# A change to a kernel

A Trainium2 kernel in raw Bass. Each change is traced through the code before it is run; then its result is given, and at the end why.

## The inputs

From the reference program:

~~~python
kernel_name = 'mk_conv_preact_d4_conv_nchw64_r2_d1e8b8'
~~~

The reference program's inputs, by name, type and shape:

~~~text
x: float32 [32, 32, 32, 32]
L0_conv_Wg: float32 [32, 8]
L0_conv_bg: float32 [8]
L0_conv_Wexp: float32 [8, 32, 32, 3, 3]
L0_conv_bexp: float32 [8, 32]
L1_conv_w_route: float32 [4, 32]
L1_conv_b_route: float32 [4]
L1_conv_w_experts: float32 [4, 32, 32, 3, 3]
L2_conv_codebook: float32 [512, 32]
L3_conv_w_grid: float32 [18, 32]
L3_conv_b_grid: float32 [18]
L3_conv_w_conv: float32 [32, 32, 3, 3]
~~~

## The kernel

This version passes the check below. Parts that the changes do not touch are left out, as marked.

~~~python
from contextlib import ExitStack
import numpy as np
import concourse.bass as bass
from concourse import mybir
ALU = mybir.AluOpType
ACT = mybir.ActivationFunctionType
AX = mybir.AxisListType
F32 = mybir.dt.float32
U32 = mybir.dt.uint32
B, C, H, W = 32, 32, 32, 32
PIX = H * W
IMG = 4
GROUPS = B // IMG
P = IMG * C
PS = 8
NV = H // PS + 1
PATCHES = NV * NV
WIN = PS + 2
G0 = NV * PS + 2
WROW = WIN * WIN
CUT = PS * WIN
E0 = 8
# ... lines 23 to 25 left out
TAPS = 9
# ... lines 27 to 29 left out
KC = NBLK // XB
XW = BLK + 1
SET = IMG
HALVES = 2
HELD = 4
TURNED = 3
DENSE = 3
STRUNG = HALVES * DENSE
FETCHED = TAPS - STRUNG
TENTS = 3
SPREADS = 4
# ... lines 41 to 48 left out
CODES = 512
# ... lines 50 to 55 left out
EXPERT = 3 * C * 3 * C
PICK = EXPERT // 2
ITEMS = PATCHES * IMG
SLICES = 3
XS = IMG * NV * CUT
# ... lines 61 to 72 stand in the diff
    ctx = ExitStack()
    with ctx:
        def sb(name, shape, dt=F32):
            return ctx.enter_context(nc.sbuf_tensor(name, shape, dt))
        def bank(name):
            return ctx.enter_context(nc.psum_tensor(name, [128, 512], F32))
        def sem(name):
            return ctx.enter_context(nc.semaphore(name))
        ident = sb("ident_sb", [128, 128])
        spread = sb("spread", [2 * E0, 2, C])
        ones = sb("ones_sb", [128, 128])
        rank = sb("rank_sb", [ITEMS, E0])
        grid = sb("grid_sb", [128, 2, TILES * TAPS])
        wg = sb("wg_sb", [C, E0])
        bg = sb("bg_sb", [ITEMS, E0])
# ... lines 88 to 90 left out
        cb2 = sb("cb2", [128, CODES])
        negone = sb("negone", [C, 1])
# ... lines 93 to 97 left out
        kept = sb("kept", [128, KEPT, PIX])
# ... lines 99 to 104 left out
        arena = sb("arena", [128, 2 * SLICE + IMG * KC * XW * 2 * C])
        slice0 = sb("slice0", [128, SLICE])
        slices = [slice0[:], arena[:, 0:SLICE], arena[:, SLICE:2 * SLICE]]
        xs0 = [a[0:3 * C, 0:XS].rearrange("p (i n s) -> p i n s", i=IMG, s=CUT) for a in slices]
        w0 = [a[0:3 * C, XS:].rearrange("p (n i d o) -> p n i d o", i=IMG, d=3, o=C) for a in slices]
        win = arena[:, 0:PATCHES * WROW].rearrange("p (n s) -> p n s", s=WROW)
        pairs = sb("pairs", [128, IMG, EIGHTH, 2, C])
        zrow = arena[0:96, PICK:PICK + ZCUTS * 128].rearrange("p (m n) -> p m n", m=ZCUTS)
        raw = arena[:, 2 * SLICE:].rearrange("p (k i n) -> p k i n", k=KC, i=IMG)
        wsum = sb("wsum", [128, PATCHES])
        feat = sb("feat", [ITEMS, C])
        feat_t = sb("feat_t", [C, ITEMS])
# ... lines 117 to 123 stand in the diff
        yc = yc_sb[:]
        yb = arena[:, SLICE:SLICE + NV * ROWN]
        xp1 = sb("xp1", [128, G1 * G1])
        sm1 = sb("sm1", [128, 4, IMG, E1])
# ... lines 128 to 132 left out
        code = sb("code", [128, HEAVY, IMG, 8], U32)
        words = sb("words", [128, HEAVY, IMG, C])
        q2 = arena[:, SLICE + NV * ROWN:SLICE + NV * ROWN + PIX]
        pos = sb("pos", [128, 2, IMG, TILES * TAPS])
        near = sb("near", [128, 2, IMG, TILES, STRUNG, XW])
        block = sb("block", [128, IMG * TILES, STRUNG])
        rowsum_sb = sb("rowsum", [128, G0, NV])
        rowsum = rowsum_sb[:]
        z = sb("z", [128, TILES, IMG, STRUNG])
        lent = sb("lent", [128, SPREADS * STRUNG * 128 + 2 * IMG * KC * XW * C])
        zs = lent[:, 0:SPREADS * STRUNG * 128].rearrange("p (u n) -> p u n", u=SPREADS)
# ... lines 144 to 147 left out
        place = sb("place", [128, IMG * TILES * FETCHED])
        corner = sb("corner", [128, 2, IMG * TILES * FETCHED], U32)
        fetched = sb("fetched", [128, FETCHES, FETCHED, CORNERS, C])
        weighted = sb("weighted", [128, TURNED, CORNERS, FETCHED, C])
# ... lines 152 to 161 stand in the diff
        cbsq = fin[0:C, 0:CODES]
        P0, P1, P2, P3, P4, P5, P6, PT = [bank(f"bank{n}") for n in range(8)]
# ... lines 164 to 169 stand in the diff
        win_dram = nc.dram_tensor("windows", [IMG, C * PATCHES, WROW], F32).ap()
        sum_dram = nc.dram_tensor("window_means", [IMG, C * PATCHES], F32).ap()
        y_dram = nc.dram_tensor("y_patches", [IMG, C * PATCHES, PS * PS], F32).ap()
        z_dram = [nc.dram_tensor(f"z_rows_{h}", [TILES * IMG, STRUNG * 128], F32).ap() for h in range(2)]
        pairs_dram = [nc.dram_tensor(f"row_pairs_{h}", [IMG * TY * TX, 2 * C], F32).ap() for h in range(2)]
        loaded = sem("loaded")
        loaded_later = sem("loaded_later")
        zeroed = sem("zeroed")
        sq_ready = sem("sq_ready")
        norms_ready = sem("norms_ready")
        x_loaded = [sem(f"x_loaded{n}") for n in range(KEPT)]
        var_ready = sem("var_ready")
        sd_ready = sem("sd_ready")
        win_ready = sem("win_ready")
        win_out = [sem(f"win_out{i}") for i in range(IMG)]
        sliced = [sem(f"sliced{n}") for n in range(SLICES)]
# ... lines 186 to 194 stand in the diff
        feat_turned = sem("feat_turned")
        feat_sb = sem("feat_sb")
        logit_ready = sem("logit_ready")
        diff_ready = sem("diff_ready")
        exp_ready = sem("exp_ready")
        route_ready = sem("route_ready")
        route_t = sem("route_t")
# ... lines 202 to 204 left out
        conv0_done = sem("conv0_done")
# ... lines 206 to 259 left out
        engines = ctx.enter_context(nc.Block())
# ... lines 261 to 276 left out
        def added_by_pool(J):
# ... lines 278 to 280 left out
            name = [name for name, (lo, hi) in PLACE.items() if lo <= reached < hi][0]
# ... lines 282 to 285 left out
        def by_pool(J):
            return POOL_SUMS[J + 1]
        def by_dve(J):
            return J + 1 - POOL_SUMS[J + 1]
# ... lines 290 to 295 stand in the diff
                return max(4 * g - 3, 0)
            return 4 * g + n + (1 if g < GROUPS - 1 else 0)
        @engines.sync
        def _(sp):
            for dst, src in (
                (ident[:], A["ident"]), (spread[:, 0, :], A["gate_of"]),
                (ones[:], A["ones"]), (rank[:], A["first_rank"]), (grid[:], A["grid"]),
                (bg[:], A["bg"].partition_broadcast(ITEMS)), (wg[:], A["Wg"]),
                (row_at[:], A["row_at"]), (column_at[:], A["column_at"].partition_broadcast(128)),
            ):
                sp.dma_start(dst, src).then_inc(loaded, 16)
            sp.wait_ge(zeroed, 1)
            sp.dma_start(spread[0:E0, 1, :], A["bexp"]).then_inc(loaded, 16)
            for i in range(IMG):
                r = slice(C * i, C * (i + 1))
                sp.dma_start(wgrid[r, 2 * TAPS * i:2 * TAPS * (i + 1)], A["w_grid"]).then_inc(loaded, 16)
            def store(b, h):
                sp.wait_ge(fin_ready, 2 * b + h + 1)
                sp.dma_start(A["out"][P * b:P * (b + 1), 512 * h:512 * (h + 1)],
                             fin[:, 512 * h:512 * (h + 1)]).then_inc(stored[h], 16)
            def spread_rows(N):
# ... lines 317 to 323 left out
                src = z_dram[b % 2]
                sp.dma_start(zs[:, N % SPREADS, :],
                             bass.AP(src.tensor, src.offset + STRUNG * 128 * n, [[0, 128], [1, STRUNG * 128]])
                             ).then_inc(spread_in[N % SPREADS], 16)
            def load_picture(b):
# ... lines 329 to 333 left out
                src = pairs_dram[b % 2]
                for q in range(XB):
                    for k in range(KC):
                        x = BLK * (XB * k + q) + 1
                        sp.dma_start(raw[H * q:H * (q + 1), k],
                                     bass.AP(src.tensor, src.offset + 2 * C * (IMG * TX + x),
                                             [[IMG * TX * 2 * C, H], [TX * 2 * C, IMG], [1, XW * 2 * C]])
                                     ).then_inc(picture_loaded[q], 16)
            def pair_top(b):
                dst = pairs_dram[b % 2]
                for i in range(IMG):
                    sp.dma_start(bass.AP(dst.tensor, dst.offset + 2 * C * (TX * i + 1) + C,
# ... lines 346 to 358 left out
                sp.wait_ge(wsum_ready, k + 1)
                sp.dma_start(sum_dram.rearrange("i (c n) -> (i c) n", c=C), wsum[:]).then_inc(wsum_out, 16)
            def features_in(k):
                sp.wait_ge(wsum_out, 16 * (k + 1))
# ... lines 363 to 372 stand in the diff
            def store_weights(k, h):
                sp.wait_ge(w_picked[h], 16 * k)
                sp.dma_start(w_dram[:, h, :], picked).then_inc(w_out, 16)
            def stack_rows(g):
                sp.wait_ge(xn1_ready, g + 1)
                for i in range(IMG):
# ... lines 379 to 394 stand in the diff
                    a = win_dram[i].rearrange("(p c) s -> c p s", c=C)[:, NV * v:NV * (v + 1)]
# ... lines 396 to 405 stand in the diff
                    for J in halves_at(g, name, first, end):
                        half(J)
                full = MOST * C // PATCHES
                def y_out_rows(part, rows, n0, n1):
# ... lines 410 to 418 left out
                        sp.wait_ge(y_out[i], 16 * (2 * g + part + 1))
                        sp.dma_start(yb[C * i + c0:C * i + c1, :],
                                     y_dram[i].rearrange("(c n) s -> c (n s)", c=C)[c0:c1]).then_inc(y_in, 16)
                at("row0", 0, 3)
# ... lines 423 to 432 stand in the diff
                y_out_rows(0, NV - 1, 0, MOST)
                if k:
                    features_in(k)
                y_in_rows(0, 0, full)
# ... lines 437 to 456 left out
                if k:
                    load_slice(k, 0)
                at("norm3")
                if k:
                    load_slice(k, 1)
# ... lines 462 to 465 left out
                at("near", 1)
                if g == 0:
                    for N in range(SPREADS + 1):
                        spread_rows(N)
# ... lines 470 to 477 stand in the diff
                half(J)
            store(GROUPS - 1, 1)
            for h in range(2):
                sp.wait_ge(stored[h], 16 * GROUPS)
        @engines.gpsimd
        def _(pool):
            pool.wait_ge(zeroed, 1)
            for i in range(IMG):
                r = slice(C * i, C * (i + 1))
                pool.dma_start(wroute[r, i, :], A["w_route"]).then_inc(loaded_later, 16)
            pool.dma_start(wmix[:], A["w_mix"]).then_inc(loaded_later, 16)
            pool.dma_start(broute[:], A["b_route"].partition_broadcast(128)).then_inc(loaded_later, 16)
            pool.dma_start(cb2[0:C, :], A["codebook_t"]).then_inc(loaded_later, 16)
            pool.dma_start(bgrid[:], A["b_grid"].partition_broadcast(128)).then_inc(loaded_later, 16)
            for r in range(3):
                pool.dma_start(wc[:, r, :], A["w_conv"][PARTK * r:PARTK * (r + 1), :]).then_inc(loaded_later, 16)
            def pick_weights(k, h):
                pool.wait_ge(expert_ready, k + 1)
                if h > 0:
                    pool.wait_ge(w_out, 16 * (2 * k - 1))
                if h == 0:
# ... lines 499 to 519 stand in the diff
                for x in (0, TX - 1):
                    pool.dma_start(bass.AP(dst.tensor, dst.offset + 2 * C * x,
                                           [[IMG * TX * 2 * C, TY], [TX * 2 * C, IMG], [1, 2 * C]]),
                                   fetched[0:TY, 0].rearrange("p k q c -> p (k q c)")[:, 0:IMG * 2 * C].rearrange(
                                       "p (i n) -> p i n", i=IMG)).then_inc(edges_out[h], 16)
                for y, a in ((0, 0), (TY - 1, 1)):
                    pool.dma_start(bass.AP(dst.tensor, dst.offset + 2 * C * (IMG * TX * y + 1) + C * a,
# ... lines 527 to 529 left out
            def fetch(N, k):
# ... lines 531 to 544 left out
                pool.indirect_dma_start(fetched[:, N % FETCHES, k].rearrange("p q c -> p (q c)"), None,
                                        pairs_dram[b % 2],
                                        bass.IndirectOffsetOnAxis(ap=corner[:, b % 2, at:at + 1], axis=0)
                                        ).then_inc(fetched_in[N % FETCHES], 16)
            def windows(k):
                pool.wait_ge(xn0_ready, k + 1)
                if k > 0:
                    pool.wait_ge(conv0_done, NV * k)
# ... lines 553 to 555 left out
                for v in range(NV):
                    a = grid0[:, PS * v:PS * v + WIN, :]
                    m = pool.tensor_copy(win[:, NV * v:NV * (v + 1), :].rearrange("p n (r q) -> p n r q", q=WIN),
                                         bass.AP(a.tensor, a.offset, [a.ap[0], [PS, NV], [G0, WIN], [1, WIN]]))
                m.then_inc(win_ready, 1)
            def look_up(g, t, i):
# ... lines 562 to 565 left out
                pool.indirect_dma_start(words[:, T % HEAVY, i, :], None, A["codebook"],
                                        bass.IndirectOffsetOnAxis(ap=code[:, T % HEAVY, i, 0:1], axis=0)
                                        ).then_inc(words_in[T % HEAVY], 16)
            def subtract(g):
# ... lines 570 to 572 left out
                shape = [128, IMG * TILES, STRUNG, XW]
                e = near[:, g % 2].rearrange("p i t d x -> p (i t) d x")
                v = pos[:, 0].rearrange("p i (t k) -> p (i t) k", k=TAPS)[:, :, 0:STRUNG].unsqueeze(3)
# ... lines 576 to 578 left out
            def add_columns(J):
                N, d = divmod(J, HALVES)
                y = strip[:, J % HELD]
# ... lines 582 to 590 left out
            def half(J):
                N, d = divmod(J, HALVES)
                if d == 1:
                    fetch(N + FETCHES, 0)
                if J > 0 and added_by_pool(J - 1):
                    add_columns(J - 1)
                if d == 1:
# ... lines 598 to 605 stand in the diff
                k = g + 1 if g + 1 < GROUPS else None
                def at(name, first=0, end=None):
                    for J in halves_at(g, name, first, end):
                        half(J)
# ... lines 610 to 638 left out
        def _(act):
            def load_x(k):
                if k >= KEPT:
                    act.wait_ge(fin_ready, 2 * (k - KEPT + 1))
                act.dma_start(kept[:, k % KEPT, :], A["x"][P * k:P * (k + 1), :]).then_inc(x_loaded[k % KEPT], 16)
# ... lines 644 to 646 left out
            def copy_result(k):
# ... lines 648 to 651 left out
                act.copy(fin[:, 128 * t:128 * (t + 1)], PO).then_inc(result_sb, 1)
            def copy_samples(N):
                act.wait_ge(samp_turned, N + 1)
                act.copy(samp_t[:, N % SET], PT[0:PARTK, 0:384].rearrange("p (r n) -> p r n", r=3)).then_inc(samp_sb, 1)
            def make_tent(N, piece):
# ... lines 657 to 662 left out
                if piece < KC:
                    w = tent[:, N % TENTS].rearrange("p c d n -> p c (d n)")
                    act.activation(w[:, piece], zs[:, N % SPREADS, :], ACT.Abs, bias=row_at[:, piece:piece + 1])
                else:
                    act.drain()
                    w = tent[:, N % TENTS].rearrange("p c d n -> p (c d n)")
                    act.activation(w, w, ACT.Relu, bias=1.0, scale=-1.0).then_inc(tent_ready, 1)
            def order_picture(b, i):
# ... lines 671 to 677 left out
                act.copy(picture[:, b % 2, i].rearrange("p k (c x) -> p k c x", c=C),
                         raw[:, :, i].rearrange("p k (x y c) -> p k y c x", x=XW, y=2)[:, :, 0]).then_inc(picture_ready, 1)
            def half(J):
# ... lines 681 to 685 left out
                if d == 0 and N % GROUP_TILES >= GROUP_TILES - IMG:
                    order_picture(N // GROUP_TILES + 1, N % GROUP_TILES - GROUP_TILES + IMG)
                if d == 0:
                    make_tent(N + 2, 0)
# ... lines 690 to 711 stand in the diff
            def front(g):
                k = g + 1 if g + 1 < GROUPS else None
                def at(name, first=0, end=None):
                    for J in halves_at(g, name, first, end):
                        half(J)
                if k and k >= KEPT:
                    load_x(k)
# ... lines 719 to 737 left out
                def stage(t, i):
# ... lines 739 to 741 left out
                    act.copy(xs2[2 * C * (i % 2):2 * C * (i % 2) + C, i // 2, :], xn2[C * i:C * (i + 1), 128 * t:128 * (t + 1)]).then_inc(staged2, 1)
# ... lines 743 to 757 left out
                for m in range(FLATS):
                    act.wait_ge(cells_t, FLATS * g + m + 1)
                    n = slice(4 * (m % 2), 4 * (m % 2) + 4)
                    act.copy(pairs[:, :, n, m // 2], CELLS[m % 2][:, :].rearrange("p (n i c) -> p i n c", n=4, i=IMG)
# ... lines 762 to 767 left out
                dst = pairs_dram[g % 2]
                for r in range(4):
                    act.dma_start(bass.AP(dst.tensor, dst.offset + 2 * C * (IMG * TX + EIGHTH * r + 1),
# ... lines 771 to 775 left out
                act.copy(zrow, P0[0:96, 0:ZCUTS * 128].rearrange("p (m n) -> p m n", m=ZCUTS)).then_inc(rows_sb, 1)
# ... lines 777 to 785 left out
                at("near", 1)
                if g == 0:
                    for i in range(IMG):
                        order_picture(0, i)
# ... lines 790 to 807 stand in the diff
                half(J)
            copy_samples(ALL - 2)
            copy_samples(ALL - 1)
            copy_result(ALL // SET - 1)
        @engines.vector
        def _(dve):
            def x_of(g):
                return kept[:, g % KEPT, :]
            def stat(src, h):
                dve.bn_stats(stats[:, h, :], src[:, h * 512:(h + 1) * 512])
            def norm(g, n, src, dst):
                for h in range(2):
                    if n == 0 or (n > 1 and h > 0):
                        stat(src, h)
# ... lines 822 to 834 left out
                return dve.tensor_scalar(dst, src if len(dst.shape) == 2 else src.rearrange("p (h w) -> p h w", w=W),
# ... lines 836 to 843 left out
            def prepare():
                for t in (xp1[:], xs2[:], cb2[C:2 * C, :], cb2[2 * C:, :], xn2_sb[:, PIX:]):
                    dve.memset(t, 0.0)
                dve.drain()
# ... lines 848 to 860 stand in the diff
            def half(J):
                N, d = divmod(J, HALVES)
                b, n = divmod(N, GROUP_TILES)
                t, i = divmod(n, IMG)
# ... lines 865 to 867 left out
                if J >= HELD:
                    if added_by_pool(J - HELD):
                        dve.wait_ge(summed, by_pool(J - HELD))
                    elif all(added_by_pool(j) for j in range(J - HELD + 1, J)):
                        dve.drain()
                y = strip[:, J % HELD].rearrange("p (d c) x -> p d c x", d=DENSE)
# ... lines 874 to 884 left out
                if not added_by_pool(J):
# ... lines 886 to 888 left out
                    dve.tensor_reduce(samp[:, N % TURNED, PARTK * d:PARTK * (d + 1)], strip[:, J % HELD], AX.X, ALU.add
# ... lines 890 to 894 left out
            def corners(g, at):
# ... lines 896 to 905 left out
                for i in range(IMG):
                    n = slice(TILES * FETCHED * i, TILES * FETCHED * (i + 1))
# ... lines 908 to 916 left out
            def add_x(b, h):
                dve.wait_ge(result_sb, TILES * b + 4 * (h + 1))
                c = slice(512 * h, 512 * (h + 1))
                dve.tensor_tensor(fin[:, c], fin[:, c], x_of(b)[:, c], ALU.add).then_inc(fin_ready, 1)
            grid0 = xp0[:].rearrange("p (h w) -> p h w", w=G0)
            def normalise(k):
                dve.wait_ge(x_loaded[k % KEPT], 16 * (k // KEPT + 1))
# ... lines 924 to 926 left out
            def features(k):
                dve.drain()
                a = xp0[:]
                dve.tensor_reduce(rowsum, bass.AP(a.tensor, a.offset, [a.ap[0], [G0, G0], [PS, NV], [1, WIN]]),
# ... lines 931 to 933 left out
                dve.tensor_reduce(wsum[:].rearrange("p (v h) -> p v h", h=NV),
                                  bass.AP(a.tensor, a.offset, [a.ap[0], [PS * NV, NV], [1, NV], [NV, WIN]]),
                                  AX.X, ALU.add)
                dve.drain()
                dve.tensor_scalar(wsum[:], wsum[:], 1.0 / (WIN * WIN), None, ALU.mult).then_inc(wsum_ready, 1)
            def copy_features(k):
                dve.wait_ge(feat_turned, k + 1)
                dve.tensor_copy(feat_t[:], P4[0:C, 128:128 + ITEMS]).then_inc(feat_sb, 1)
            def route(k):
                dve.wait_ge(logit_ready, k + 1)
                dve.tensor_tensor(lg[:, 0], P4[0:ITEMS, 0:E0], bg[:], ALU.add)
                dve.drain()
                dve.tensor_reduce(mx[:, 0:1], lg[:, 0], AX.X, ALU.max)
                dve.drain()
                dve.tensor_scalar(lg[:, 1], lg[:, 0], mx[:, 0:1], None, ALU.subtract).then_inc(diff_ready, 1)
                dve.scalar_tensor_tensor(out=lg[:, 3], in0=lg[:, 0], scalar=mx[:, 0:1], in1=rank[:],
                                         op0=ALU.is_equal, op1=ALU.mult)
# ... lines 951 to 960 stand in the diff
                    m = dve.tensor_scalar(expert[:, h:h + 1], mx[:, 1:2], -2.0, float(2 * E0 + h), ALU.mult, ALU.add)
                m.then_inc(expert_ready, 1)
                dve.tensor_scalar(lg[:, 4], lg[:, 3], mx[:, 1:2], None, ALU.is_equal)
            def gates(k):
# ... lines 965 to 970 left out
            def copy_route(k):
                dve.wait_ge(route_t, k + 1)
                dve.tensor_copy(rt_t[:].rearrange("p n i -> p (n i)"), P4[0:2 * E0, 256:256 + ITEMS]).then_inc(route_t_sb, 1)
            def copy_gates(k):
                dve.wait_ge(gate_done, k + 1)
                dve.tensor_copy(gb[:].rearrange("p a n -> p (a n)"), P4[:, 384:384 + 2 * PATCHES]).then_inc(gate_ready, 1)
            def front(g):
# ... lines 978 to 982 left out
                def gate(v):
                    dve.wait_ge(conv0_done, NV * g + v + 1)
                    y = yc[:, v * ROWN:(v + 1) * ROWN].rearrange("p (n s) -> p n s", s=PS * PS)
                    n = slice(NV * v, NV * (v + 1))
# ... lines 987 to 1028 left out
                dve.tensor_tensor(sm1[:, 1], P0[:, 0:IMG * E1].rearrange("p (i e) -> p i e", e=E1),
# ... lines 1030 to 1076 left out
                def residual(h):
                    c = slice(512 * h, 512 * (h + 1))
                    dve.wait_ge(q_done, TILES * g + 4 * (h + 1))
                    dve.tensor_tensor(q2[:, c], P4[:, :], xn2[:, c], ALU.subtract).then_inc(q_read, 1)
# ... lines 1081 to 1107 left out
                for h in range(2):
                    for a in range(2):
                        src = PP[h][:, 0:ht * IMG * 2 * TAPS].rearrange(
                            "p (t i k a) -> p a i t k", t=ht, i=IMG, a=2)[:, a]
                        dst = pos[:, a].rearrange("p i (t k) -> p i t k", k=TAPS)[:, :, ht * h:ht * (h + 1), :]
                        at_grid = grid[:, a].rearrange("p (t k) -> p t k", k=TAPS)[:, ht * h:ht * (h + 1)].unsqueeze(1)
                        dve.tensor_tensor(dst, src, at_grid.broadcast_to([128, IMG, ht, TAPS]), ALU.add).then_inc(off_read, 1)
# ... lines 1115 to 1120 left out
                px = every[:, 0, :, 0:STRUNG]
                py = every[:, 1, :, 0:STRUNG]
# ... lines 1123 to 1135 left out
                dve.tensor_tensor(z[:].rearrange("p t i d -> p i t d"), u.rearrange("p (i t) d -> p i t d", i=IMG),
                                  py.rearrange("p (i t) d -> p i t d", i=IMG), ALU.add).then_inc(rows_ready, 1)
                at("rows")
                corners(g, every[:, :, :, STRUNG:TAPS])
# ... lines 1140 to 1152 stand in the diff
                half(J)
            add_x(GROUPS - 1, 1)
        @engines.tensor
        def _(pe):
# ... lines 1157 to 1165 left out
            def turn_samples(N):
# ... lines 1167 to 1173 left out
                for r in range(HALVES):
                    pe.transpose(PT[0:PARTK, 128 * r:128 * (r + 1)], samp[:, N % TURNED, PARTK * r:PARTK * (r + 1)],
                                 ident[:])
                for q in range(CORNERS):
                    m = pe.matmul(PT[0:PARTK, 256:384], weighted[:, N % TURNED, q].rearrange("p k c -> p (k c)"), ident[:],
                                  start=(q == 0), stop=(q == CORNERS - 1), is_transpose=True)
                m.then_inc(samp_turned, 1)
            def strips(N, d):
# ... lines 1182 to 1187 left out
                for e in range(DENSE):
                    for c in range(KC):
                        m = pe.matmul(STRIPS[j % 3][:, XW * C * e:XW * C * (e + 1)],
                                      tent[:, N % TENTS, c, DENSE * d + e], picture[:, b % 2, i, c],
# ... lines 1192 to 1200 left out
            def features(k):
                pe.wait_ge(feat_loaded, 16 * (k + 1))
                if k == 0:
                    pe.wait_ge(loaded, LOADS)
# ... lines 1205 to 1210 stand in the diff
            def turn_route(k):
                pe.wait_ge(route_ready, k + 1)
                pe.transpose(P4[0:2 * E0, 256:256 + ITEMS], lg[:, 4:6].rearrange("p a e -> p (a e)"),
                             ident[0:ITEMS, 0:ITEMS]).then_inc(route_t, 1)
            def spread_gates(k):
                pe.wait_ge(route_t_sb, k + 1)
                for a in range(2):
                    for i in range(IMG):
                        m = pe.matmul(P4[C * i:C * (i + 1), 384 + PATCHES * a:384 + PATCHES * (a + 1)], spread[:, a, :],
                                      rt_t[:, :, i], start=True, stop=True)
                m.then_inc(gate_done, 1)
            def front(g):
                k = g + 1 if g + 1 < GROUPS else None
# ... lines 1224 to 1232 stand in the diff
                        pe.wait_ge(conv0_read, NV * g + v - 1)
# ... lines 1234 to 1243 stand in the diff
                    at(f"row{v}")
                conv(NV - 1)
                at("y")
                if k:
                    features(k)
                at("features")
# ... lines 1250 to 1258 stand in the diff
                if g > 0:
                    pe.wait_ge(cells_sb, FLATS * g)
                grid1 = xs1.rearrange("p i (h w) -> p i h w", w=G1)
                for h in range(2):
                    for dx in range(3):
                        for i in range(IMG):
                            m = pe.matmul(PP[h][C * i:C * (i + 1), :], mix[:, i, C * dx:C * (dx + 1)],
                                          grid1[:, i, H // 2 * h:H // 2 * (h + 1), dx:dx + W],
                                          start=(dx == 0), stop=(dx == 2))
                    m.then_inc(conv1_done, 1)
# ... lines 1269 to 1274 stand in the diff
                    pe.wait_ge(staged2, n + 1)
                    if n >= 2:
                        pe.wait_ge(score_read, n - 1)
                    half = slice(2 * C * (i % 2), 2 * C * (i % 2 + 1))
                    pe.matmul(SCORES[n % 2][:, :], xs2[half, i // 2, :], cb2[half, :], start=True, stop=True
                              ).then_inc(score_done, 1)
                def turn_words(t):
# ... lines 1282 to 1287 left out
                    pe.transpose(P4[:, 128 * (t % 4):128 * (t % 4 + 1)],
                                 words[:, T % HEAVY].rearrange("p i c -> p (i c)"), ident[:]).then_inc(q_done, 1)
                for t in range(TILES):
                    for i in range(IMG):
# ... lines 1292 to 1297 stand in the diff
                        if i == 1 and t == 0 and k:
                            turn_route(k)
                        if i == 1 and t == 1 and k:
                            spread_gates(k)
# ... lines 1302 to 1309 stand in the diff
                    n = IMG * 2 * TAPS
                    m = pe.matmul(PP[t // ht][:, n * (t % ht):n * (t % ht + 1)],
                                  xn2[:, 128 * t:128 * (t + 1)], wgrid[:], start=True, stop=True)
                m.then_inc(off_done, 1)
                for f in range(FLATS):
# ... lines 1315 to 1318 left out
                    for n in range(4):
                        first = W * (f // 2) + 4 * (f % 2) + n
                        m = pe.transpose(CELLS[f % 2][:, 128 * n:128 * (n + 1)],
                                         xn2_sb[:, first:first + EIGHTH * 127 + 1:EIGHTH], ident[:])
# ... lines 1323 to 1326 left out
                for m in range(ZCUTS):
                    last = pe.transpose(P0[0:96, 128 * m:128 * (m + 1)], zt[:, 96 * m:96 * (m + 1)], ident[:])
                last.then_inc(rows_turned, 1)
                at("near")
            features(0)
# ... lines 1332 to 1339 stand in the diff
                half(J)
            turn_samples(ALL - 2)
            turn_samples(ALL - 1)
            convolve(ALL // SET - 1)
LOADS = 16 * (10 + IMG)
LOADS_LATER = 16 * (IMG + 4 + 3)
def constants():
    f = np.float32
    gate = np.zeros((2 * E0, C), f)
    gate[E0:] = 1
# ... lines 1350 to 1358 left out
    return {
        "ident": np.eye(128, dtype=f),
        "gate_of": gate,
        "ones": np.ones((128, 128), f),
        "first_rank": np.tile(np.arange(E0, 0, -1, dtype=f), (ITEMS, 1)),
        "grid": grid.reshape(128, 2, TILES * TAPS),
# ... lines 1365 to 1368 left out
def kernel(**inputs):
    import concourse.bacc as bacc
    from concourse.bass_utils import run_bass_kernel_spmd
    a = {k: np.asarray(v) for k, v in inputs.items()}
    arrays = {
        "x": a["x"].reshape(B * C, PIX),
# ... lines 1375 to 1380 stand in the diff
        "w_mix": a["L1_conv_w_experts"].transpose(3, 2, 0, 4, 1).reshape(3 * C, E1, 3 * C),
        "codebook": a["L2_conv_codebook"],
        "codebook_t": a["L2_conv_codebook"].T,
        "w_grid": a["L3_conv_w_grid"].T,
        "b_grid": a["L3_conv_b_grid"],
        "w_conv": a["L3_conv_w_conv"].transpose(2, 3, 1, 0).reshape(TC, C),
    }
    arrays.update(constants())
    arrays = {f"in_{k}": np.ascontiguousarray(v) for k, v in arrays.items()}
    nc = bacc.Bacc("TRN2", target_bir_lowering=False, num_devices=1)
    aps = {k: nc.dram_tensor(f"in_{k}", arrays[f"in_{k}"].shape, mybir.dt.from_np(arrays[f"in_{k}"].dtype),
                             kind="ExternalInput").ap() for k in INPUTS}
# ... lines 1393 to 1395 left out
    return r.results[0]["out"].reshape(B, C, H, W)
~~~

## The check

Each version is built for the chip and then run in the instruction-level simulator with its race detector on. The run must end, and the outputs must be finite and agree with the reference within bounds. A version can fail by a data race, a semaphore race, a deadlock, NaN or inf, wrong values, a read of memory that it has not written, or a refusal by the build. The simulator fills memory that was never written with NaN and refuses most reads of bytes that still belong to an earlier tile.

## Change 1, to the kernel above

~~~diff
--- before.py
+++ after.py
@@ -61,12 +61,14 @@
 SLICE = XS + IMG * NV * 3 * C
 KEPT = 4
 SLICED = 16 * (3 * IMG + 1)
+STEPS = 8
+PIECE = C // STEPS
 GROUP_TILES = 32
 SCORE_HALVES = 20
 WHOLE = float(3 << 22)
 FAR = 35.0
 MIDDLE = FAR * (NBLK - 1) / 2 + (H + 1) / 2
-INPUTS = ["x", "Wg", "bg", "Wexp", "bexp", "w_route", "b_route", "w_mix", "codebook", "codebook_t",
+INPUTS = ["x", "Wg", "bg", "Wexp", "Wexp_t", "bexp", "w_route", "b_route", "w_mix", "codebook", "codebook_t",
           "w_grid", "b_grid", "w_conv", "ident", "gate_of", "ones",
           "first_rank", "grid", "row_at", "column_at"]
 def build(nc, A):
@@ -117,7 +119,7 @@
         lg = sb("lg", [ITEMS, 6, E0])
         mx = sb("mx", [ITEMS, 4])
         expert = sb("expert", [ITEMS, 2], U32)
-        first_expert = sb("first_expert", [IMG * NV, NV, 2], U32)
+        hot = sb("hot", [2 * C + E0, ITEMS])
         rt_t = sb("rt_t", [2 * E0, PATCHES, IMG])
         gb = sb("gb", [128, 2, PATCHES])
         yc_sb = sb("yc", [128, NV * ROWN])
@@ -152,10 +154,14 @@
         tent = sb("tent", [128, TENTS, KC, STRUNG, 128])
         xs1 = arena[0:3 * C, 2560:2560 + IMG * H * G1].rearrange("p (i n) -> p i n", i=IMG)
         picked = arena[0:ITEMS, 0:PICK]
-        first_picked = [tent[:].rearrange("p u c d n -> p (u c d n)")[0:ITEMS, 0:PICK],
-                        lent[0:ITEMS, STRUNG * 128:STRUNG * 128 + PICK]]
+        every_expert = tent[:].rearrange("p u c d n -> p (u c d n)")[:, 0:C * 3 * C]
         picture = lent[:, SPREADS * STRUNG * 128:].rearrange("p (h i k n) -> p h i k n", h=2, i=IMG, k=KC)
         strip = sb("strip", [128, HELD, DENSE * C, XW])
+        first_xs = xs0 + [lent[0:3 * C, XS * n:XS * (n + 1)].rearrange("p (i n s) -> p i n s", i=IMG, s=CUT)
+                          for n in range(NV - SLICES)]
+        first_w = w0 + [a.rearrange("p (n i d o) -> p n i d o", i=IMG, d=3, o=C)
+                        for a in (lent[0:3 * C, 2 * XS:2 * XS + SLICE - XS],
+                                  strip[0:3 * C].rearrange("p u c x -> p (u c x)"))]
         samp = sb("samp", [128, TURNED, HALVES * PARTK])
         samp_t = sb("samp_t", [PARTK, SET, 3, 128])
         fin = sb("fin", [128, PIX])
@@ -164,6 +170,7 @@
         PO = P2[:, 0:128]
         PP = [P0, P1, P2, P3, P4]
         STRIPS = [P3, P5, P6]
+        DRAWN = [[P0, P1, P2], [P3, P5, P6]]
         SCORES = [P0, P1]
         CELLS = [P4, P1]
         w_dram = nc.dram_tensor("picked_weights", [ITEMS, 2, PICK], F32).ap()
@@ -186,9 +193,12 @@
         expert_ready = sem("expert_ready")
         w_picked = [sem(f"w_picked{h}") for h in range(2)]
         w_out = sem("w_out")
-        first_named = sem("first_named")
+        experts_in = sem("experts_in")
+        hot_ready = sem("hot_ready")
+        drawn = sem("drawn")
+        drawn_dve = sem("drawn_dve")
+        drawn_act = sem("drawn_act")
         first_in = [sem(f"first_in{v}") for v in range(NV)]
-        first_out = [sem(f"first_out{v}") for v in range(NV)]
         wsum_ready = sem("wsum_ready")
         wsum_out = sem("wsum_out")
         feat_loaded = sem("feat_loaded")
@@ -290,6 +300,22 @@
         def beside_score(t, i):
             n = IMG * t + i
             return SCORE_HALVES * n // (IMG * TILES), SCORE_HALVES * (n + 1) // (IMG * TILES)
+        def drawn_by_act(j, d):
+            return d == 2 or (d == 1 and j % 2 == 1)
+        def drawn_through(j, by_act):
+            return sum(drawn_by_act(n, d) == by_act for n in range(j + 1) for d in range(3))
+        def draw(j, d, v):
+            src = DRAWN[j % 2][d][0:3 * C, 0:PIECE * ITEMS].rearrange("p (o n) -> p n o", o=PIECE)
+            o = slice(PIECE * j, PIECE * (j + 1))
+            items = IMG * NV
+            if v == 1:
+                src = src[:, items:3 * items].rearrange("p (s n) o -> p s n o", s=2)
+                dst = arena[0:3 * C, 0:2 * SLICE].rearrange("p (s n) -> p s n", s=2)[:, :, XS:].rearrange(
+                    "p s (n d o) -> p s n d o", d=3, o=C)[:, :, :, d, o]
+            else:
+                src = src[:, items * v:items * (v + 1)]
+                dst = first_w[v].rearrange("p n i d o -> p (n i) d o")[:, :, d, o]
+            return dst, src
         MOST = (NV - 1) * NV
         def root_at(g, n):
             if n == 0:
@@ -363,10 +389,13 @@
                 sp.dma_start(feat[:], sum_dram.rearrange("i (n c) -> n i c", c=C)).then_inc(feat_loaded, 16)
             def windows(k):
                 sp.wait_ge(win_ready, k + 1)
-                if k > 0:
-                    sp.wait_ge(sliced[0], SLICED * 2 * k)
-                    sp.wait_ge(sliced[1], SLICED * 2 * k)
-                    sp.wait_ge(sliced[2], SLICED * k)
+                if k == 1:
+                    for v in range(NV):
+                        sp.wait_ge(first_in[v], 16 * 3 * IMG)
+                elif k > 1:
+                    sp.wait_ge(sliced[0], SLICED * 2 * (k - 1))
+                    sp.wait_ge(sliced[1], SLICED * 2 * (k - 1))
+                    sp.wait_ge(sliced[2], SLICED * (k - 1))
                 for i in range(IMG):
                     sp.dma_start(win_dram[i].rearrange("(c n) s -> c (n s)", c=C),
                                  win[C * i:C * (i + 1)].rearrange("p n s -> p (n s)")).then_inc(win_out[i], 16)
@@ -379,16 +408,23 @@
                     for dy in range(3):
                         sp.dma_start(xs1[C * dy:C * (dy + 1), i], xp1[C * i:C * (i + 1), G1 * dy:G1 * (dy + H)]
                                      ).then_inc(stacked[i // 2], 16)
+            def load_first(v):
+                for i in range(IMG):
+                    if v == 0:
+                        sp.wait_ge(win_out[i], 16)
+                    a = win_dram[i].rearrange("(p c) s -> c p s", c=C)[:, NV * v:NV * (v + 1)]
+                    for dy in range(3):
+                        sp.dma_start(first_xs[v][C * dy:C * (dy + 1), i], a[:, :, dy * WIN:dy * WIN + CUT]
+                                     ).then_inc(first_in[v], 16)
             def load_slice(k, v):
                 if v >= SLICES:
                     sp.wait_ge(conv0_done, NV * k + v - SLICES + 1)
                 elif v == 0:
                     for i in range(IMG):
                         sp.wait_ge(win_out[i], 16 * (k + 1))
-                    if k > 0:
-                        sp.wait_ge(w_out, 16 * 2 * k)
-                        sp.wait_ge(conv0_done, NV * k - 1)
-                elif v == 2 and k > 0:
+                    sp.wait_ge(w_out, 16 * 2 * k)
+                    sp.wait_ge(conv0_done, NV * k - 1)
+                elif v == 2:
                     sp.wait_ge(rows_out, 16 * k)
                 s = v % SLICES
                 for i in range(IMG):
@@ -396,10 +432,9 @@
                     for dy in range(3):
                         sp.dma_start(xs0[s][C * dy:C * (dy + 1), i], a[:, :, dy * WIN:dy * WIN + CUT]
                                      ).then_inc(sliced[s], 16)
-                if k > 0:
-                    sp.dma_start(w0[s].rearrange("p n i d o -> p (n i) (d o)"),
-                                 w_dram[IMG * NV * v:IMG * NV * (v + 1)].rearrange("n h (p w) -> (h p) n w", w=3 * C)
-                                 ).then_inc(sliced[s], 16)
+                sp.dma_start(w0[s].rearrange("p n i d o -> p (n i) (d o)"),
+                             w_dram[IMG * NV * v:IMG * NV * (v + 1)].rearrange("n h (p w) -> (h p) n w", w=3 * C)
+                             ).then_inc(sliced[s], 16)
             def front(g):
                 k = g + 1 if g + 1 < GROUPS else None
                 def at(name, first=0, end=None):
@@ -423,10 +458,11 @@
                 if g > 0:
                     load_slice(g, 2)
                 at("row0", 3)
-                load_slice(g, SLICES)
+                if g > 0:
+                    load_slice(g, SLICES)
                 for v in range(1, NV - 1):
                     at(f"row{v}")
-                    if v + SLICES < NV:
+                    if g > 0 and v + SLICES < NV:
                         load_slice(g, v + SLICES)
                     if v == 2 and k:
                         features_out(k)
@@ -470,8 +506,8 @@
             features_out(0)
             features_in(0)
             windows(0)
-            for v in range(SLICES):
-                load_slice(0, v)
+            for v in range(NV):
+                load_first(v)
             for g in range(GROUPS):
                 front(g)
             for J in range(LEFT, HALVES * ALL):
@@ -499,21 +535,12 @@
                     pool.wait_ge(conv1_done, 2 * k)
                     for i in range(IMG):
                         pool.wait_ge(win_out[i], 16 * (k + 1))
-                    pool.wait_ge(sliced[0], SLICED * 2 * k)
-                    pool.wait_ge(sliced[1], SLICED * 2 * k)
-                    pool.wait_ge(sliced[2], SLICED * k)
+                    if k > 1:
+                        pool.wait_ge(sliced[0], SLICED * 2 * (k - 1))
+                        pool.wait_ge(sliced[1], SLICED * 2 * (k - 1))
+                        pool.wait_ge(sliced[2], SLICED * (k - 1))
                 pool.indirect_dma_start(picked, None, A["Wexp"],
                                         bass.IndirectOffsetOnAxis(ap=expert[:, h:h + 1], axis=0)).then_inc(w_picked[h], 16)
-            def pick_first(v):
-                n = slice(IMG * NV * v, IMG * NV * (v + 1))
-                if v == 0:
-                    pool.wait_ge(expert_ready, 1)
-                else:
-                    pool.wait_ge(first_named, 16 * (NV - 1))
-                for h in range(2):
-                    at = expert[0:IMG * NV, h:h + 1] if v == 0 else first_expert[:, v, h:h + 1]
-                    pool.indirect_dma_start(first_picked[h][n], None, A["Wexp"],
-                                            bass.IndirectOffsetOnAxis(ap=at, axis=0)).then_inc(first_in[v], 16)
             grid0 = xp0[:].rearrange("p (h w) -> p h w", w=G0)
             def clear_edges(h):
                 dst = pairs_dram[h]
@@ -598,8 +625,6 @@
                     fetch(N + FETCHES, 1)
                     fetch(N + FETCHES, 2)
             windows(0)
-            for v in range(NV):
-                pick_first(v)
             for h in range(2):
                 clear_edges(h)
             for g in range(GROUPS):
@@ -690,22 +715,16 @@
                     make_tent(N + 2, 1)
                 else:
                     make_tent(N + 2, 2)
-            def store_first(v):
-                n = slice(IMG * NV * v, IMG * NV * (v + 1))
-                act.wait_ge(first_in[v], 16 * 2)
-                for h in range(2):
-                    act.dma_start(w_dram[n, h, :], first_picked[h][n]).then_inc(first_out[v], 16)
-            def load_first(v):
-                s = v % SLICES
-                if v == 1:
-                    for i in range(IMG):
-                        act.wait_ge(win_out[i], 16)
-                if v >= SLICES:
-                    act.wait_ge(conv0_done, v - SLICES + 1)
-                act.wait_ge(first_out[v], 16 * 2)
-                act.dma_start(w0[s].rearrange("p n i d o -> p (n i) (d o)"),
-                              w_dram[IMG * NV * v:IMG * NV * (v + 1)].rearrange("n h (p w) -> (h p) n w", w=3 * C)
-                              ).then_inc(sliced[s], 16)
+            def draw_first():
+                for i in range(IMG):
+                    act.wait_ge(win_out[i], 16)
+                for j in range(STEPS):
+                    act.wait_ge(drawn, j + 1)
+                    for d in range(3):
+                        if drawn_by_act(j, d):
+                            for v in (0, 1, 3, 4):
+                                m = act.copy(*draw(j, d, v))
+                            m.then_inc(drawn_act, 1)
             def route(k):
                 act.wait_ge(diff_ready, k + 1)
                 act.activation(lg[:, 2], lg[:, 1], ACT.Exp).then_inc(exp_ready, 1)
@@ -790,18 +809,14 @@
                     for N in range(2):
                         for piece in range(KC + 1):
                             make_tent(N, piece)
-            for k in range(KEPT):
+            load_x(0)
+            for d in range(3):
+                act.dma_start(every_expert[C * d:C * d + E0], A["Wexp_t"][:, d]).then_inc(experts_in, 16)
+            for k in range(1, KEPT):
                 load_x(k)
             root(0, 0)
             route(0)
-            act.wait_ge(expert_ready, 1)
-            for v in range(1, NV):
-                act.dma_start(first_expert[:, v], expert[IMG * NV * v:IMG * NV * (v + 1)]).then_inc(first_named, 16)
-            for v in range(NV):
-                store_first(v)
-                if v > 0:
-                    load_first(v - 1)
-            load_first(NV - 1)
+            draw_first()
             for g in range(GROUPS):
                 front(g)
             for J in range(LEFT, HALVES * ALL):
@@ -848,13 +863,25 @@
                 for h in range(2):
                     dve.memset(xs2[2 * C * h + C:2 * C * h + C + 1, :, :], 1.0)
                 dve.memset(negone[:], -1.0)
+                dve.wait_ge(loaded, LOADS)
                 dve.wait_ge(loaded_later, LOADS_LATER)
                 g = grid[:].rearrange("p a (t k) -> p a t k", k=TAPS)
                 bias = bgrid[:].rearrange("p (k a) -> p a k", a=2).unsqueeze(2)
                 dve.tensor_tensor(g, g, bias.broadcast_to([128, 2, TILES, TAPS]), ALU.add)
                 dve.tensor_tensor(cbsq, cb2[0:C, :], cb2[0:C, :], ALU.mult).then_inc(sq_ready, 1)
+            def draw_first():
+                for i in range(IMG):
+                    dve.wait_ge(win_out[i], 16)
+                for j in range(STEPS):
+                    dve.wait_ge(drawn, j + 1)
+                    for d in range(3):
+                        if not drawn_by_act(j, d):
+                            for v in (0, 1, 3, 4):
+                                m = dve.tensor_copy(*draw(j, d, v))
+                            m.then_inc(drawn_dve, 1)
+            def add_norms():
                 dve.wait_ge(norms_ready, 1)
-                dve.tensor_copy(cb2[C:C + 1, :], P5[C:C + 1, :])
+                dve.tensor_copy(cb2[C:C + 1, :], PT[C:C + 1, :])
                 dve.tensor_scalar(cb2[0:C, :], cb2[0:C, :], 2.0, None, ALU.mult)
                 dve.drain()
                 dve.tensor_copy(cb2[2 * C:4 * C, :], cb2[0:2 * C, :])
@@ -951,10 +978,7 @@
                 dve.drain()
                 dve.tensor_reduce(mx[:, 1:2], lg[:, 3], AX.X, ALU.max)
                 dve.drain()
-                if k == 1:
-                    for v in range(NV):
-                        dve.wait_ge(first_in[v], 16 * 2)
-                elif k > 1:
+                if k > 1:
                     for h in range(2):
                         dve.wait_ge(w_picked[h], 16 * (k - 1))
                 for h in range(2):
@@ -1140,13 +1164,18 @@
                 at("near")
             normalise(0)
             features(0)
-            dve.wait_ge(loaded, LOADS)
+            prepare()
             copy_features(0)
             route(0)
             gates(0)
+            dve.wait_ge(route_t, 1)
+            for d in range(3):
+                m = dve.tensor_copy(hot[C * d:C * d + E0, :], P4[0:E0, 256:256 + ITEMS])
+            m.then_inc(hot_ready, 1)
             copy_route(0)
             copy_gates(0)
-            prepare()
+            draw_first()
+            add_norms()
             for g in range(GROUPS):
                 front(g)
             for J in range(LEFT, HALVES * ALL):
@@ -1205,6 +1234,20 @@
                 else:
                     pe.wait_ge(cells_sb, FLATS * (k - 1))
                 pe.transpose(P4[0:C, 128:128 + ITEMS], feat[:], ident[0:ITEMS, 0:ITEMS]).then_inc(feat_turned, 1)
+            def draw_weights():
+                pe.wait_ge(experts_in, 16 * 3)
+                pe.wait_ge(hot_ready, 1)
+                for j in range(STEPS):
+                    if j >= 2:
+                        pe.wait_ge(drawn_dve, drawn_through(j - 2, False))
+                        pe.wait_ge(drawn_act, drawn_through(j - 2, True))
+                    for u in range(PIECE):
+                        for d in range(3):
+                            r = slice(C * d, C * d + E0)
+                            o = 3 * C * (PIECE * j + u)
+                            m = pe.matmul(DRAWN[j % 2][d][0:3 * C, ITEMS * u:ITEMS * (u + 1)],
+                                          every_expert[r, o:o + 3 * C], hot[r, :], start=True, stop=True)
+                    m.then_inc(drawn, 1)
             def weigh_features(k):
                 pe.wait_ge(feat_sb, k + 1)
                 pe.matmul(P4[0:ITEMS, 0:E0], feat_t[:], wg[:], start=True, stop=True).then_inc(logit_ready, 1)
@@ -1224,9 +1267,18 @@
                 def at(name, first=0, end=None):
                     for J in halves_at(g, name, first, end):
                         half(J)
+                def keep_running(n):
+                    if g == 0:
+                        for _ in range(n):
+                            pe.matmul(P6[:, 0:128], ident[:], ident[:], start=True, stop=True)
                 def conv(v):
                     s = v % SLICES
-                    pe.wait_ge(sliced[s], SLICED * ((g if s == 2 else 2 * g + v // SLICES) + 1))
+                    if g == 0:
+                        pe.wait_ge(first_in[v], 16 * 3 * IMG)
+                        xs, w = first_xs[v], first_w[v]
+                    else:
+                        pe.wait_ge(sliced[s], SLICED * ((g - 1 if s == 2 else 2 * (g - 1) + v // SLICES) + 1))
+                        xs, w = xs0[s], w0[s]
                     if v < 2 and g > 0:
                         pe.wait_ge(rows_sb, g)
                     if NV * g + v >= 2:
@@ -1234,10 +1286,10 @@
                     for n in range(NV):
                         for dx in range(3):
                             for i in range(IMG):
-                                a = xs0[s][:, i, n, dx:CUT]
+                                a = xs[:, i, n, dx:CUT]
                                 a = bass.AP(a.tensor, a.offset, [a.ap[0], [WIN, PS], [1, PS]])
                                 m = pe.matmul(PP[v % 2][C * i:C * (i + 1), PS * PS * n:PS * PS * (n + 1)],
-                                              w0[s][:, n, i, dx, :], a, start=(dx == 0), stop=(dx == 2))
+                                              w[:, n, i, dx, :], a, start=(dx == 0), stop=(dx == 2))
                     m.then_inc(conv0_done, 1)
                 for v in range(NV - 1):
                     conv(v)
@@ -1250,9 +1302,11 @@
                 if k:
                     weigh_features(k)
                 at("pool")
+                keep_running(60)
                 pe.wait_ge(pooled, g + 1)
                 pe.matmul(P0[:, 0:IMG * E1], ones[:], sm1[:, 3].rearrange("p i e -> p (i e)"), start=True, stop=True).then_inc(rlog_ready, 1)
                 at("mix")
+                keep_running(35)
                 pe.wait_ge(bd_ready, g + 1)
                 for n in range(2):
                     pe.wait_ge(stacked[n], 16 * 6 * (g + 1))
@@ -1269,6 +1323,7 @@
                     if h == 0:
                         at("conv1")
                 at("norm2")
+                keep_running(8)
                 pe.wait_ge(x2_ready, 2 * (g + 1))
                 def scores(t, i):
                     n = IMG * (TILES * g + t) + i
@@ -1292,6 +1347,7 @@
                         if i % 2 == 0:
                             scores(t, i)
                             scores(t, i + 1)
+                            keep_running(6)
                         at("scores", *beside_score(t, i))
                         if i == 0 and t > 1:
                             turn_words(t - 2)
@@ -1302,8 +1358,10 @@
                 turn_words(TILES - 2)
                 at("spell")
                 at("pick")
+                keep_running(12)
                 turn_words(TILES - 1)
                 at("norm3")
+                keep_running(18)
                 pe.wait_ge(xn3_ready, g + 1)
                 ht = TILES // 2
                 for t in range(TILES):
@@ -1332,8 +1390,11 @@
             weigh_features(0)
             turn_route(0)
             spread_gates(0)
+            draw_weights()
             pe.wait_ge(sq_ready, 1)
-            pe.matmul(P5[C:C + 1, :], negone[:], cbsq, start=True, stop=True).then_inc(norms_ready, 1)
+            pe.matmul(PT[C:C + 1, :], negone[:], cbsq, start=True, stop=True).then_inc(norms_ready, 1)
+            pe.wait_ge(drawn_dve, drawn_through(STEPS - 1, False))
+            pe.wait_ge(drawn_act, drawn_through(STEPS - 1, True))
             for g in range(GROUPS):
                 front(g)
             for J in range(LEFT, HALVES * ALL):
@@ -1375,6 +1436,7 @@
         "Wg": a["L0_conv_Wg"],
         "bg": a["L0_conv_bg"],
         "Wexp": a["L0_conv_Wexp"].transpose(0, 3, 2, 4, 1).reshape(2 * E0, PICK),
+        "Wexp_t": a["L0_conv_Wexp"].transpose(0, 4, 1, 3, 2).reshape(E0, 3, C * 3 * C),
         "bexp": a["L0_conv_bexp"],
         "w_route": a["L1_conv_w_route"].T,
         "b_route": a["L1_conv_b_route"],
~~~

### Trace

1. Hunks in order.
 - Constants STEPS=8 and PIECE=4; input `Wexp_t`.
 - `first_expert` becomes `hot` [72,100].
 - `first_picked` becomes `every_expert` in `tent`; `first_xs`/`first_w` alias slice0, arena, `lent` and `strip`.
 - `DRAWN` banks P0,P1,P2 / P3,P5,P6.
 - Semaphores experts_in, hot_ready, drawn, drawn_dve, drawn_act replace first_named and first_out.
 - Helper `draw`.
 - sync: `windows` waits, `load_first`, `load_slice` limited to k>0.
 - gpsimd: `pick_first` gone, `sliced` waits shifted.
 - scalar: `draw_first`, expert loads.
 - vector: `prepare` earlier, `hot` copies, `draw_first`, `add_norms` through PT, route wait dropped for k=1.
 - tensor: `draw_weights`, `keep_running` into P6, new `conv` waits, norms into PT.
 - Host array `Wexp_t`.

2. Sizes. NV=5, ITEMS=100, XS=4·5·80=1600, SLICE=1600+1920=3520. `first_xs[3]` and `[4]` are lent 0:1600 and 1600:3200; `first_w[3]` is lent 3200:5120. STRUNG=6, so `zs` is 3072 wide and lent runs beyond it by 2·IMG·KC·XW·C. One STRIPS bank takes 96·XW ≤ 512 columns, so XW ≤ 5; strip is 4·96·XW, and with XW=5 that is 1920, exactly n=5. KC=2 then gives lent 5632 ≥ 5120. `tent` holds 3·2·6·128=4608 ≥ 3072. BLK and KC values are in left-out lines, but these fit the printed views. SBUF grows by 400−40 bytes per partition.

3. Are the drawn values the right weights? The old layout of `Wexp` is (e, dy, c, dx, o), read as rows (dy c) and columns (dx o). `Wexp_t` is transpose(0,4,1,3,2): (e, dx, o, dy, c). For step j, piece u, tap d, `o = 3*C*(PIECE*j+u)` selects 96 values (dy c), the 96 output partitions. `hot` supplies [8,100]. The result sits at columns 100u..100u+99; four pieces use 400 of 512 columns. `draw` reads `(o n) -> p n o` and writes outputs 4j..4j+3. At j=7 these are 28..31. v=0 takes items 0:20, v=1 takes 20:60 split as s=2 onto arena offsets 1600 and 3520+1600, v=3 takes 60:80, v=4 takes 80:100. Items are ordered n·4+i by `i (n c) -> n i c`, matching `(n i)`. Every d and o of all five weight views gets written.

4. Is `hot` a one-hot? `turn_route` transposes lg[:,4:6]; lg[:,4] is `lg3 is_equal mx1`, so P4 rows 0:8 are the choice. The rank multiplication breaks ties. The three copies land at partitions 0, 32, 64, the same rows that `every_expert[C*d:C*d+E0]` fills. The three loads give experts_in 48, and tensor waits for `16 * 3`. Reads of P4 quadrant 0 cannot meet a tensor write: the next P4 matmul is in `spread_gates`, behind route_t_sb, which vector raises afterwards.

5. Row tiles into one bank? The Trainium skill's PSUM page forbids different row tiles in one bank at once. Here d picks both the row group (0, 32, 64) and the bank `DRAWN[j%2][d]`, so each bank sees only one row tile. Step j=2 reuses P0..P2 after `drawn_through(0, False)`=2 and `(0, True)`=1, which are vector's d=0,1 and scalar's d=2. For j=1 vector takes P3 and scalar P5 and P6. The two readers never share a bank in a step, and a reader lagging on j is kept from j+2's writes by both waits. Totals are 12 and 12 at j=7, waited before `front(0)`, so conv into P0/P1 is safe, and the weights are complete.

6. `drawn` rides on the last matmul, d=2. The skill's tensor engine page says matmuls complete in program order, so all twelve are covered.

7. Do draw writes into the arena hit `win` (0:2500) while it goes out? Both `draw_first` functions wait `win_out[i], 16` for all four i. `load_first(0)` waits all four before v=1 reaches the arena. Its destinations (xs) are disjoint from weight columns.

8. `conv` at g=0 waits `16 * 3 * IMG`=192; load_first issues 12 DMAs of 16 per v. At g=1, v=0 needs SLICED·1, v=3 SLICED·2, slot 2 SLICED·1; at g=3, v=4 needs SLICED·6. These agree with loads now starting at k=1. `windows(1)` waits all first_in; `windows(2)` waits two loads of slots 0 and 1 and one of slot 2, exactly group 1's reads.

9. Dropped waits at k=1. `pick_weights(1,0)` overwrites arena 0:4608; conv1_done ≥ 2 lies after conv0 of group 0 on tensor, which waited first_in, and win_out ≥ 32 covers the outgoing windows. `w_dram` has no reader before store_weights(1). `expert` from k=0 has no reader, so the k=1 overwrite needs no wait for one.

10. Could startup deadlock? `prepare` now stands before `copy_features`. Its `loaded` wait needs zeroed, which the earlier code already obtained before its own `loaded` wait preceding `prepare`. loaded_later is issued before gpsimd's windows(0). LOADS counts 9+1+4=14. Vector then runs route, gates, hot, copy_route, copy_gates, draw_first, matching tensor's turn_route, spread_gates, draw_weights. sq_ready precedes; add_norms waits norms_ready, which tensor issues after step 7's matmuls with no vector dependence beyond draw_first. No cycle.

11. Borrowed buffers. `tent` is next written by make_tent from scalar, after it waited drawn=8. `strip`, `zs` and `picture` receive tile data that depends on group 0's later stages, after all conv0. The first halves consume group 0's tent, so none can precede it.

12. `keep_running` writes P6[:,0:128], whose last reader (scalar, j=7) is waited. All its calls precede `at("near")`, so strips have not yet been placed in P6. PT: vector reads row 32 before any sample exists, and turn_samples needs samples from vector.

13. The riskiest new access is conv 4 of group 0 reading weights from `strip`, closed by the two final drawn waits before `front(0)`, with strip's later writers behind conv0_done. Hidden placement lines leave some residue, but every printed path closes, so a pass is forecast.

Verdict before the run: it passes the check (chance of passing: 87 in 100).

### Result

The version passed the check.

## Why change 1 passed

A near version failed with a data race:

~~~text
RaceCondition: Single-core race (core 0)
READ(grid_sb) without proper synchronization with prior op WRITE(grid_sb) that updates loaded to 80, but this READ only waited on loaded >= 0. The prior op is SDMA packets on HWDGE queue of SP (qSPDynamicHW) engines 0,1,2,3,4,5,6,7,8,9,10,11,12,13,14,15 (#4 on engine 0).
Prior Instruction I-56 :  SP DMACopy out=[dt.float32@grid_sb_set:[[144, 128], [1, 144]]] in=[dt.float32@in_grid_set:[[144, 128], [1, 144]]] queue=qSPDynamicHW mode=Copy oob_is_err=True cce_op=AluOpType.bypass single_packet=False ant_dge_precooked=True  update:S[loaded]+=16
[cut]
~~~

From that version to this one:

~~~diff
--- before.py
+++ after.py
@@ -864,4 +864,5 @@
                     dve.memset(xs2[2 * C * h + C:2 * C * h + C + 1, :, :], 1.0)
                 dve.memset(negone[:], -1.0)
+                dve.wait_ge(loaded, LOADS)
                 dve.wait_ge(loaded_later, LOADS_LATER)
                 g = grid[:].rearrange("p a (t k) -> p a t k", k=TAPS)
@@ -1165,5 +1166,4 @@
             features(0)
             prepare()
-            dve.wait_ge(loaded, LOADS)
             copy_features(0)
             route(0)
~~~

The riskiest part of the reordering is the move of `prepare()` ahead of `copy_features(0)`. `prepare` reads `grid` in `dve.tensor_tensor(g, g, bias..., ALU.add)`, and sync fills `grid` with the fifth of its DMAs on `loaded`, so 5·16 = 80 is the value in the message.

Before the change, `dve.wait_ge(loaded, LOADS)` stood after `features(0)`, ahead of everything down to `prepare()`. The near version moved `prepare()` up but left that wait behind it. Its run reports a read of `grid_sb` that had "only waited on loaded >= 0". `loaded_later` does not help, because it counts gpsimd's loads.

In this version the wait is inside `prepare`, before the `grid` read. `LOADS` = 16·14 = 224 is the full total of the nine, one and four sync loads, so it covers every transfer. The same wait still precedes `route(0)`, which reads `bg` and `rank`.

The rule comes from the message and from the Trainium skill's DMA page: only the full completion count shows that the data has landed.

The new drawing path holds too. Bank reuse waits on `drawn_dve` and `drawn_act`, and the weights are complete at 12 and 12 before `front(0)`.

The trace in hindsight. The forecast was right. Steps 5, 7 and 8 carried it: bank reuse, the outgoing windows and the `first_in` counts. No step states a falsehood. Step 10 met the deciding `loaded` wait but tested it only for deadlock; no step named the `grid` read that it orders, which is the place where the near version failed. Recounts agree: 14 loads, 12 and 12 draws, 192 per `first_in`, 1920 columns in `strip`. Step 2 rests on `KC` and `XW`, whose values are left out; step 10 on the left-out increment of `zeroed`; steps 11 and 12 on left-out waits and placement of halves. The pass settles those doubts for the simulator; a chip run is not run.

To carry over. When a setup routine is moved earlier on one engine, list each DMA-filled buffer it reads and check that a wait for that load's own semaphore, at the full count, stands before the read in the new order.
